# A change to a kernel

A Trainium2 kernel in raw Bass. Each change is traced through the code before it is run; then its result is given, and at the end why.

## The inputs

The reference program's inputs, by name, type and shape:

~~~text
x: float32 [8, 56, 256]
ctx_2048: float32 [8, 1500, 256]
mask_BxS2_ff1: float32 [8, 1500]
L0_xattn_Wq: float32 [256, 2048]
L0_xattn_Wk: float32 [256, 512]
L0_xattn_Wv: float32 [256, 512]
L0_xattn_Wo: float32 [2048, 256]
L0_xattn_q_norm_w: float32 [128]
L0_xattn_k_norm_w: float32 [128]
L0_ffn_gate_w: float32 [256, 8]
L0_ffn_w_gate: float32 [8, 256, 176]
L0_ffn_w_up: float32 [8, 256, 176]
L0_ffn_w_down: float32 [8, 176, 256]
L0_ffn_sw_gate: float32 [256, 352]
L0_ffn_sw_up: float32 [256, 352]
L0_ffn_sw_down: float32 [352, 256]
L1_xattn_Wq: float32 [256, 256]
L1_xattn_bq: float32 [256]
L1_xattn_Wk: float32 [256, 256]
L1_xattn_bk: float32 [256]
L1_xattn_Wv: float32 [256, 256]
L1_xattn_bv: float32 [256]
L1_xattn_Wqf: float32 [64, 16]
L1_xattn_Wkf: float32 [64, 16]
L1_xattn_Wo: float32 [256, 256]
L1_xattn_bo: float32 [256]
L1_ffn_router_weight: float32 [8, 256]
L1_ffn_gate_up_proj: float32 [8, 352, 256]
L1_ffn_down_proj: float32 [8, 256, 176]
L1_ffn_sh_gate_w: float32 [704, 256]
L1_ffn_sh_up_w: float32 [704, 256]
L1_ffn_sh_down_w: float32 [256, 704]
L1_ffn_shared_gate_w: float32 [1, 256]
~~~

## The kernel

This version passes the check below. Parts that the changes do not touch are left out, as marked.

~~~python
# ... lines 1 to 3 stand in the diff
from concourse import mybir
F32 = mybir.dt.float32
F32R = mybir.dt.float32r
ALU = mybir.AluOpType
ACT = mybir.ActivationFunctionType
AX = mybir.AxisListType.X
B = 8
S = 56
D = 256
DC = D // 128
NTOK = B * S
TT = 4
TP = NTOK // TT
SK = 1500
KC = 3
CH = SK // KC
KT = 12
KP = SK // KT
TPC = KT // KC
NH = 16
HD = 128
G = 4
HG = NH // G
QG = HG * S
U = 2
QU = 2 * QG
NJ = NH * S // TP
HE = 16
FD = 64
FEAT = NH * FD
RV = HE + 1
NP = HE // 2
E = 8
# ... lines 37 to 42 left out
LN_EXP = "natural_log_exp_and_others"
LN_EPS = 1e-5
RMS_EPS = 1e-6
def wait(eng, sem, value):
    if isinstance(value, int) and value <= 0:
        return
    eng.wait_ge(sem, value)
def identity(nc, pool, tile, n, memset_done, ident_done):
    nc.gpsimd.memset(tile, 0.0).then_inc(memset_done, 1)
    pool.wait_ge(memset_done, 1)
# ... lines 53 to 61 stand in the diff
            self.nc.all_engine_barrier()
    def sb(self, name, shape, dt=F32):
        tile = self.ctx.enter_context(self.nc.sbuf_tensor(f"{self.name}_{name}", shape, dt))
        self.at[name] = self.nc.sbuf_base - math.prod(shape[1:]) * 4
        return tile
    def ps(self, name, shape):
        return self.ctx.enter_context(self.nc.psum_tensor(f"{self.name}_{name}", shape, F32))
    def sem(self, name):
        self.sems.append(self.nc.alloc_semaphore(f"{self.name}_{name}"))
        return self.sems[-1]
def mm3(nc, out, w_hi, w_lo, x_hi, x_lo, start, stop):
# ... lines 73 to 98 stand in the diff
        rstd = p.sb("rstd", [TP, TT])
        guess = p.sb("guess", [TP, TT])
        xnT = [p.sb(f"xnT{i}", [128, DC, NTOK], F32R) for i in range(2)]
        raw_q = p.sb("raw_q", [128, DC, 2 * HD])
# ... lines 103 to 117 stand in the diff
            "const_loaded", "fmap_set", "f_loaded", "f_hi_done", "f_split", "m_loaded", "set0", "zeros_set"))
# ... lines 119 to 121 left out
        t_hi, t_lo, k_done, ks_hi, ks_lo = (p.sem(s) for s in ("t_hi", "t_lo", "k_done", "ks_hi", "ks_lo"))
        v_done, v_set, v_mask = (p.sem(s) for s in ("v_done", "v_set", "v_mask"))
        feat_done, kp_low, kp_high, sums_done = (p.sem(s) for s in ("feat_done", "kp_low", "kp_high", "sums_done"))
        kv_taken, kv_turned, tmp_done, kv_done = (p.sem(s) for s in ("kv_taken", "kv_turned", "tmp_done", "kv_done"))
        x_loaded, stats_done, mv_done, var_done, guess_done, newton, xn_done, turned_done, x_hi, x_lo = (
            p.sem(s) for s in ("x_loaded", "stats_done", "mv_done", "var_done", "guess_done", "newton", "xn_done",
                               "turned_done", "x_hi", "x_lo"))
        a_loaded, a_hi, a_lo = (p.sem(s) for s in ("a_loaded", "a_hi", "a_lo"))
        q_loaded, q_hi, q_lo, nw_loaded, nw_done = (p.sem(s) for s in (
            "q_loaded", "q_hi", "q_lo", "nw_loaded", "nw_done"))
        proj_done, proj_free, sq_done, sq_hi, sq_lo, mean_done, mean_free, rs_done = (p.sem(s) for s in (
            "proj_done", "proj_free", "sq_done", "sq_hi", "sq_lo", "mean_done", "mean_free", "rs_done"))
# ... lines 134 to 143 stand in the diff
            return slice(n, n + 1) if isinstance(n, int) else bass.ds(n, 1)
# ... lines 145 to 159 left out
        def run_peeled(eng, step):
            step(0, True, False)
# ... lines 162 to 169 stand in the diff
                sp.dma_start(raw[:, c], src.rearrange("a (k p) n -> p (a k) n", p=128)).then_inc(loaded[c], 16)
# ... lines 171 to 195 left out
                load_heads(i)
# ... lines 197 to 204 stand in the diff
                for k in range(DC):
# ... lines 206 to 229 left out
            def add(i, g):
# ... lines 231 to 237 left out
                for t in range(g * GROUP, (g + 1) * GROUP):
                    for r in range(4):
                        for j in range(4):
                            h = 8 * (r // 2) + 2 * j + r % 2
                            last = nc.tensor.matmul(sums[32 * j:32 * j + RV, 0, r * FD:(r + 1) * FD],
                                                    vs[:, t % RING, h, :], kp[:, t % RING, h * FD:(h + 1) * FD],
# ... lines 244 to 255 stand in the diff
                        if c == 0:
# ... lines 257 to 269 left out
            def mean_square(h, k):
                wait(pe, sq_lo, h + 1)
                wait(pe, mean_free, h + 1)
                for half in (1, 0):
                    last = nc.tensor.matmul(mean[:, 0:NTOK], mean_mat[:], sq[half][:, k, :],
                                            start=(half == 1), stop=(half == 0))
# ... lines 276 to 297 stand in the diff
                            add(i, t // GROUP - 1)
# ... lines 299 to 310 stand in the diff
                    for k, h in queries_at(i, last, t, 0):
# ... lines 312 to 316 left out
            turn_x()
# ... lines 318 to 330 stand in the diff
                nc.scalar.activation(ct[0][:, c], raw[:, c], ACT.Copy).then_inc(t_hi, 1)
# ... lines 332 to 358 left out
                nc.scalar.activation(w[0][:], raw_a[:], ACT.Copy).then_inc(a_hi, 1)
# ... lines 360 to 366 stand in the diff
                nc.scalar.activation(work[:, n % 2, :], mean[:, 0:CH], ACT.Ln, bias=eps[:, 0:1]).then_inc(kmean_free, 1)
                act.wait_ge(kmean_free, n + 1)
                nc.scalar.activation(work[:, n % 2, :], work[:, n % 2, :], ACT.Exp, scale=-0.5, bias=zero[:, 0:1])\
                    .then_inc(krs_done, 1)
            def step(i, first, last):
                for t in range(KT):
# ... lines 373 to 379 left out
                    for which in keys_at(i, first, last, t):
# ... lines 381 to 387 stand in the diff
                    for k, h in queries_at(i, last, t, ROOT_AT[last]):
# ... lines 389 to 406 left out
            nc.scalar.activation(ct[0][:, 0, 0, :], raw[:, 0, 0, :], ACT.Copy).then_inc(first_hi, 1)
            nc.scalar.activation(ct[0][:, 0, 1, :], raw[:, 0, 1, :], ACT.Copy).then_inc(t_hi, 1)
# ... lines 409 to 415 stand in the diff
            nc.scalar.activation(rstd[:], rstd[:], ACT.Exp, scale=-0.5, bias=zero[0:TP, 0:1]).then_inc(guess_done, 1)
# ... lines 417 to 421 left out
            for c in range(DC):
                act.wait_ge(turned_done, c + 1)
                nc.scalar.activation(xnT[0][:, c, :], (proj, mean)[c][:, 0:NTOK], ACT.Copy).then_inc(x_hi, 1)
# ... lines 425 to 434 stand in the diff
                    wait(dve, ks_hi, 4 * (i * KC + c) + 2 * m + h + 1)
# ... lines 436 to 454 stand in the diff
# ... lines 455 to 459 left out
            def split_first_queries(half):
                dve.wait_ge(proj_free, NH + 1)
                for y in (slice(0, NH // 2), slice(NH // 2, NH)):
                    if half == 0:
                        nc.vector.tensor_scalar(q0[0][:, y], qT[:, y, 0:S], 1.0, None, ALU.mult).then_inc(q0_hi, 1)
                    else:
                        dve.wait_ge(q0_hi, 2)
                        nc.vector.tensor_tensor(q0[1][:, y], qT[:, y, 0:S], q0[0][:, y].bitcast(F32),
# ... lines 468 to 474 stand in the diff
            def sharpen():
                dve.wait_ge(guess_done, 2)
                nc.vector.tensor_tensor(guess[:], rstd[:], rstd[:], ALU.mult).then_inc(newton, 1)
# ... lines 478 to 484 left out
            def step(i, first, last):
                for t in range(KT):
# ... lines 487 to 490 left out
                    nc.vector.tensor_scalar(vs[:, t % RING, :, 0:HE],
                                            vals_ps[0:KP, t % 2, 0:D].rearrange("p (h e) -> p h e", e=HE),
                                            masks[:, one(context(i) * KT + t), 0], None, ALU.mult).then_inc(v_set, 1)
                    wait(dve, feat_done, 2 * m + 2)
# ... lines 495 to 501 stand in the diff
                    for which in keys_at(i, first, last, t):
                        keys(*which, (0,))
                    if last and t > FIRST_KEYS_AT:
                        key_normalise(t - FIRST_KEYS_AT - 1)
                    if last and t in (7, 8):
                        split_first_queries(t - 7)
                    for k, h in queries_at(i, last, t, SQUARE_AT):
# ... lines 509 to 511 left out
                    if first and t == 5:
                        dve.wait_ge(nw_loaded, 32)
                        nc.vector.scalar_tensor_tensor(nw[:, 2:3], nw[:, 0:1], HD ** -0.5, nw[:, 1:2],
                                                       ALU.mult, ALU.mult).then_inc(nw_done, 1)
# ... lines 516 to 522 stand in the diff
            nc.vector.tensor_tensor(ct[1][:, 0, 0, :], raw[:, 0, 0, :], ct[0][:, 0, 0, :].bitcast(F32),
# ... lines 524 to 537 left out
            for t in range(TT):
                nc.vector.tensor_scalar(xn[:, t, :], x[:, t, :], mv[:, t, 0:1], rstd[:, t:t + 1],
                                        ALU.subtract, ALU.mult).then_inc(xn_done, 1)
            dve.wait_ge(f_hi_done, 1)
# ... lines 542 to 548 stand in the diff
                nc.vector.tensor_tensor(xnT[1][:, c, :], (proj, mean)[c][:, 0:NTOK], xnT[0][:, c, :].bitcast(F32),
                                        ALU.subtract).then_inc((proj_free, mean_free)[c], 1)
# ... lines 551 to 563 stand in the diff
# ... lines 564 to 573 left out
            def key_low(n):
                pool.wait_ge(k_hi, n + 1)
                nc.gpsimd.tensor_tensor(kk[:, n // 2, 2 + n % 2, :], work[:, n % 2, :],
                                        kk[:, n // 2, n % 2, :].bitcast(F32), ALU.subtract).then_inc(k_lo, 1)
# ... lines 578 to 603 left out
            nc.gpsimd.tensor_tensor(ct[1][:, 0, 1, :], raw[:, 0, 1, :], ct[0][:, 0, 1, :].bitcast(F32),
                                    ALU.subtract).then_inc(t_lo, 1)
# ... lines 606 to 625 stand in the diff
        self.zero, self.scalar_first = zero, scalar_first
        self.stats = place(f"{name}_stats", [TP, TT, 6])
        self.mv = place(f"{name}_mv", [TP, TT, 2])
        self.var = place(f"{name}_var", [TP, TT])
        self.rstd = place(f"{name}_rstd", [TP, TT])
        self.tmp = place(f"{name}_tmp", [TP, TT])
        (self.stats_done, self.mv_done, self.seeded, self.newton, self.xn_done, self.turned_done, self.x_hi, self.x_lo,
         self.copied) = (p.sem(f"{name}_{s}") for s in (
            "stats_done", "mv_done", "seeded", "newton", "xn_done", "turned_done", "x_hi", "x_lo", "copied"))
# ... lines 635 to 682 left out
    def turn(self, pe, h):
        pe.wait_ge(self.xn_done, 2 * h + 2)
        for c in range(DC):
            for i in range(2):
                y = c * HT + i * TP
                last = self.nc.tensor.transpose(self.bank[:, 6, y:y + TP],
                                                self.scratch[:, 2 * h + i, c * 128:(c + 1) * 128], self.ident[0:TP, 0:TP])
        last.then_inc(self.turned_done, 1)
# ... lines 691 to 707 left out
    def __init__(self, nc, p, x, oT, oT_at, rz, wo_dram, pick, stacks, tiles, raw, o_high, bank, ident):
        self.nc, self.x, self.oT, self.rz, self.wo_dram, self.bank, self.ident = nc, x, oT, rz, wo_dram, bank, ident
        self.pick, self.stacks, self.wo, self.raw, self.o_high = pick, stacks, tiles, raw, o_high
        self.o_low = nc.alloc_sbuf_tensor_at("tail_o_low", [128, NH, NTOK], F32R, offset=oT_at)
        self.rz_turned, self.rz_hi, self.rz_lo, self.pick_done, self.pick_set = (p.sem(s) for s in (
            "rz_turned", "rz_hi", "rz_lo", "pick_done", "pick_set"))
        self.spread_done, self.scaled, self.o_hi, self.even_lo, self.odd_lo, self.out_done, self.added, self.wo_hi = (
            p.sem(s) for s in ("wo_spread", "wo_scaled", "o_hi", "even_lo", "odd_lo", "out_done", "out_added", "wo_hi"))
        self.last_lo = p.sem("last_lo")
        self.wo_loaded = [p.sem(f"wo_loaded{i}") for i in range(4)]
        self.wo_lo = [p.sem(f"wo_lo{i}") for i in range(4)]
# ... lines 719 to 727 left out
        nc, pick = self.nc, self.pick
# ... lines 729 to 731 left out
        for half in range(2):
# ... lines 733 to 854 left out
        self.nc, self.xnT, self.bank, self.before, self.ident, self.zero = nc, xnT, bank, before, ident, zero
# ... lines 856 to 890 left out
    def turn(self, pe, r):
        pe.wait_ge(self.route, self.first(r + 1))
        for i in range(2):
            last = self.nc.tensor.transpose(self.bank[0:E + 1, 7, 64 + i * TP:64 + (i + 1) * TP], self.comb[:, i, :],
                                            self.ident[0:TP, 0:TP])
        last.then_inc(self.comb_turned, 1)
# ... lines 897 to 966 left out
        self.nc, self.x, self.xn, self.norms, self.router, self.bank, self.zero = nc, x, xn, norms, router, bank, zero
        u = UNITS[1]
        raw = {}
        for name, shape in (("gate", [128, DC, u]), ("up", [128, DC, u]), ("down", [128, BLOCKS[1], D])):
# ... lines 971 to 1011 left out
        u, whole, first = UNITS[1], UNITS[1] // 128, BLOCKS[0]
# ... lines 1013 to 1025 left out
        rows, cut = self.member[low:low + E + 1, 0:u], self.member[low:low + E, 0:u]
# ... lines 1027 to 1145 left out
class Readout:
    def __init__(self, nc, p, place, kv, x, xnT, norm, bank, ident, zero):
        self.nc, self.kv, self.x, self.xnT, self.norm, self.bank, self.ident, self.zero = (
            nc, kv, x, xnT, norm, bank, ident, zero)
# ... lines 1150 to 1165 left out
        self.wo = at("lin_wo", [128, DC, D])
        self.den = at("den", [S, 4, NH])
        self.qT = at("lin_qT", [128, DC, HT])
# ... lines 1169 to 1234 left out
    def turn(self, pe, h, pair):
        nc = self.nc
        pe.wait_ge(self.att_done, 2 * h + pair + 1)
        for i in range(2):
            for c in range(DC):
                y = c * HT + pair * TP + i * S
                last = nc.tensor.transpose(self.bank[:, 4 + h, y:y + S], self.att[:, 2 * pair + i, c * 128:(c + 1) * 128],
                                           self.ident[0:S, 0:S])
        if pair == 1:
            last.then_inc(self.t_done, 1)
# ... lines 1245 to 1278 left out
        src = self.bank[:, 4 + h, 0:DC * HT].rearrange("p (c n) -> p c n", n=HT)
# ... lines 1280 to 1290 left out
    def add(self, dve, h):
        y = slice(2 * h, 2 * h + 2)
        dve.wait_ge(self.bo_added, h + 1)
        dve.wait_ge(self.y_done, h + 1)
# ... lines 1295 to 1322 stand in the diff
        k_full, k_hi, k_lo = (p.sem(s) for s in ("k_full", "k_hi", "k_lo"))
        ring_full, ring_free = p.sem("ring_full"), p.sem("ring_free")
        nmx_done, exp_done, rz_done = (p.sem(s) for s in ("nmx_done", "exp_done", "rz_done"))
        pT_hi, pv_done, cs_hi, cs_lo = (p.sem(s) for s in ("pT_hi", "pv_done", "cs_hi", "cs_lo"))
        out_full, out_free, zsum_done = p.sem("out_full"), p.sem("out_free"), p.sem("zsum_done")
        tail = Phase(nc, ctx, "tail")
        after_ct = Places(nc, "after_ct", held["ct0"])
# ... lines 1330 to 1336 stand in the diff
        o_high = after_kk("o_high", [128, TT, NH, TP], F32R)
# ... lines 1338 to 1360 stand in the diff
        block = ctx.enter_context(nc.Block())
        NE = 3 + KC
        NS = 2 * KC
# ... lines 1364 to 1375 stand in the diff
                    y = slice(c * CH, (c + 1) * CH)
                    src = ctxT_dram[bass.ds(b, 1), :, y] if not isinstance(b, int) else ctxT_dram[b:b + 1, :, y]
                    sp.dma_start(raw_t[:, c], src.rearrange("a (k p) n -> p (a k) n", p=128)).then_inc(t_loaded[c], 16)
            def load_n(b):
                for half in range(2):
                    wait(sp, n_lo, (b - 1) * KT + (half + 1) * (KT // 2))
                    rows = slice(half * (SK // 2), (half + 1) * (SK // 2))
# ... lines 1383 to 1389 stand in the diff
                load_t(b)
# ... lines 1391 to 1411 left out
                    .then_inc(stored, 16)
# ... lines 1413 to 1418 stand in the diff
                if part == 0:
# ... lines 1420 to 1435 left out
            def output(b, u, ahead=NS):
# ... lines 1437 to 1439 left out
                for gi in range(2):
                    w = slice((2 * u + gi) * HD, (2 * u + gi + 1) * HD)
                    x = slice(gi * QG, (gi + 1) * QG)
                    for i in range(DC):
# ... lines 1444 to 1463 stand in the diff
                        wait(pe, exp_done, (2 * b + u) * NE + 3 + t // TPC + 1)
                    wait(pe, ring_free, (2 * b + u) * NR + NSC + t - 2)
                    for j in range(4):
                        last = nc.tensor.transpose(ring[0:KP, t % 3, j * TP:(j + 1) * TP],
                                                   pr[:, j, t * KP:(t + 1) * KP], ident[0:TP, 0:TP])
                    last.then_inc(ring_full, 1)
# ... lines 1470 to 1476 left out
                for t in range(KT):
# ... lines 1478 to 1493 left out
                    if closing and t == 5:
                        pe.wait_ge(rz_done, B)
                        pe.wait_ge(out_free, 2 * B - 1)
# ... lines 1497 to 1512 stand in the diff
            batch(B - 1, False, True)
# ... lines 1514 to 1522 left out
            for n in range(POSITIONS):
# ... lines 1524 to 1566 left out
                for h in range(H):
# ... lines 1568 to 1570 left out
                    if r == 13 and h == 1:
                        ln3.turn(pe, 1)
# ... lines 1573 to 1578 stand in the diff
                wait(act, proj_done, (2 * b - 2) * NS + 2 * (c + 1))
# ... lines 1580 to 1627 left out
            def batch(b, last):
                exponentials(b, 0)
# ... lines 1630 to 1637 stand in the diff
            batch(B - 1, True)
# ... lines 1639 to 1649 left out
            for n in range(POSITIONS):
# ... lines 1651 to 1676 left out
                for h in range(H):
# ... lines 1678 to 1691 left out
                    if r == 14 and h == 1:
# ... lines 1693 to 1698 stand in the diff
                nc.vector.tensor_tensor(ct[1][x], raw_t[x], ct[0][x].bitcast(F32), ALU.subtract).then_inc(t_lo, 1)
# ... lines 1700 to 1739 left out
            def scores(b, u, before):
                for j in range(4):
# ... lines 1742 to 1751 left out
# ... lines 1752 to 1757 stand in the diff
# ... lines 1758 to 1785 left out
# ... lines 1786 to 1801 stand in the diff
            batch(B - 1, False, True)
# ... lines 1803 to 1819 left out
            for n in range(POSITIONS):
# ... lines 1821 to 1904 left out
                if n in (48, POSITIONS - 1):
# ... lines 1906 to 1911 stand in the diff
# ... lines 1912 to 1925 left out
            def batch(b, last):
                for part, i in SEQ:
                    key_step(b, 1, part, i)
                if not last:
                    for s, (part, i) in enumerate(SEQ):
                        key_step(b + 1, 0, part, i)
                        for t in N_AFTER.get(s, ()):
                            split_n(b + 1, t)
            wo.set_pick(pool)
            pool.wait_ge(wo.pick_done, 4)
# ... lines 1936 to 1941 stand in the diff
# ... lines 1942 to 1975 left out
HT = 2 * TP
I32 = mybir.dt.int32
RSQRT_BITS = 1597463007.0
def build(nc, a, out):
    with ExitStack() as ctx:
        p = Phase(nc, ctx, "all")
        ident = p.sb("ident", [128, 128])
        kv = p.sb("kv", [128, B, NP, RV])
        qT = p.sb("qT", [128, NH, NTOK])
        rz = p.sb("rz", [TP, B * NJ])
        pick = p.sb("pick", [128, B * NJ], F32R)
        stacks = [p.sb(f"stack{i}", [128, TP], F32R) for i in range(2)]
        h = Phase(nc, ctx, "attention")
        wk = [h.sb(f"wk{i}", [128, DC, G * HD], F32R) for i in range(2)]
        wv = [h.sb(f"wv{i}", [128, DC, G * HD], F32R) for i in range(2)]
        ct = [h.sb(f"ct{i}", [128, KC, DC, CH], F32R) for i in range(2)]
# ... lines 1992 to 1999 stand in the diff
    from concourse.bass_utils import run_bass_kernel_spmd
# ... lines 2001 to 2035 left out
~~~

## The check

Each version is built for the chip and then run in the instruction-level simulator with its race detector on. The run must end, and the outputs must be finite and agree with the reference within bounds. A version can fail by a data race, a semaphore race, a deadlock, NaN or inf, wrong values, a read of memory that it has not written, or a refusal by the build. The simulator fills memory that was never written with NaN and refuses most reads of bytes that still belong to an earlier tile.

## Change 1, to the kernel above

~~~diff
--- before.py
+++ after.py
@@ -1,3 +1,4 @@
+import collections
 import math
 from contextlib import ExitStack
 import concourse.bass as bass
@@ -53,9 +54,10 @@
     nc.gpsimd.affine_select(out=tile, in_=tile, compare_op=ALU.not_equal, fill=1.0, base=0,
                             pattern=[[-1, n]], channel_multiplier=1).then_inc(ident_done, 1)
 class Phase:
-    def __init__(self, nc, ctx, name):
+    def __init__(self, nc, ctx, name, clears=True):
         self.nc, self.ctx, self.name, self.sems, self.at = nc, ctx, name, [], {}
-        ctx.callback(self.clear)
+        if clears:
+            ctx.callback(self.clear)
     def clear(self):
         if self.sems:
             self.nc.clear_and_free_semaphores(self.sems)
@@ -73,26 +75,34 @@
     nc.tensor.matmul(out, w_lo, x_hi, start=start, stop=False, skip_group_check=True)
     nc.tensor.matmul(out, w_hi, x_lo, start=False, stop=False, skip_group_check=True)
     return nc.tensor.matmul(out, w_hi, x_hi, start=False, stop=stop, skip_group_check=True)
-def sums_and_queries(nc, kv, qT, q0, raw, ct, kk, wk0, wv0, a, ident):
+class Places:
+    def __init__(self, nc, name, start, phase="tail"):
+        self.nc, self.name, self.end, self.phase = nc, name, -(-start // 32) * 32, phase
+    def __call__(self, name, shape, dt=F32):
+        tile = self.nc.alloc_sbuf_tensor_at(f"{self.phase}_{name}", shape, dt, offset=self.end)
+        self.end += -(-math.prod(shape[1:]) * 4 // 32) * 32
+        return tile
+Sums = collections.namedtuple("Sums", "n_loaded k_lo q0_lo kmean_free v_set kv_done turn read_blocks spent")
+def sums_and_queries(nc, n_loaded, kv, qT, q0, raw, ct, kk, wk0, wv0, raw_n, raw_n_at, shared, a, ident):
     with ExitStack() as ctx:
-        p = Phase(nc, ctx, "kvs")
+        p = Phase(nc, ctx, "kvs", False)
+        over_n = Places(nc, "over_n", raw_n_at, "kvs")
+        bv, sums_sb, tmp, eps, mean_mat, z = shared
         wk = [p.sb(f"wk{i}", [128, DC, D], F32R) for i in range(2)]
         wv = [p.sb(f"wv{i}", [128, DC, D], F32R) for i in range(2)]
-        raw_w = p.sb("raw_w", [128, 2, DC, D])
+        raw_w = over_n("raw_w", [128, 2, DC, D])
         fmap = p.sb("fmap", [128, D])
         f2 = p.sb("f2", [128, 2, D], F32R)
         bk = p.sb("bk", [128, DC])
-        bv = p.sb("bv", [128, NP, 2, HE])
         zero = p.sb("zero", [128, 1])
         masks = p.sb("masks", [KP, B * KT, 1])
         ks = kk
         vs = p.sb("vs", [KP, RING, NH, RV])
         kp = p.sb("kp", [KP, RING, FEAT])
-        sums_sb = p.sb("sums_sb", [128, 4 * FD])
-        tmp = p.sb("tmp", [128, NP, HE])
         zeros = p.sb("zeros", [KP, NH, 1])
-        x = p.sb("x", [TP, TT, D])
-        xn = p.sb("xn", [TP, TT, D])
+        x = over_n("x", [TP, TT, D])
+        xn = over_n("xn", [TP, TT, D])
+        assert over_n.end <= raw_n_at + KT * D * 4
         stats = p.sb("stats", [TP, TT, 6])
         mv = p.sb("mv", [TP, TT, 2])
         var = p.sb("var", [TP, TT])
@@ -103,15 +113,13 @@
         wq = [p.sb(f"wq{i}", [128, DC, 2 * HD], F32R) for i in range(2)]
         raw_a = p.sb("raw_a", [128, DC, G * HD])
         nw = p.sb("nw", [128, 3])
-        eps = p.sb("eps", [128, 1])
-        mean_mat = p.sb("mean_mat", [128, 128], F32R)
         work = p.sb("work", [128, 2, CH])
         sq = [p.sb(f"sq{i}", [128, 2, NTOK], F32R) for i in range(2)]
         keys_ps = p.ps("keys_ps", [128, 512])
+        proj = p.ps("proj", [128, 512])
+        sums = p.ps("sums", [128, 2, 4 * FD])
+        feat = p.ps("feat", [128, 2, 512])
         vals_ps = p.ps("vals_ps", [128, 2, 512])
-        feat = p.ps("feat", [128, 2, 512])
-        sums = p.ps("sums", [128, 2, 4 * FD])
-        proj = p.ps("proj", [128, 512])
         mean = p.ps("mean", [128, 512])
         w_loaded, w_hi, w_lo = p.sem("w_loaded"), p.sem("w_hi"), p.sem("w_lo")
         const_loaded, fmap_set, f_loaded, f_hi_done, f_split, m_loaded, set0, zeros_set = (p.sem(s) for s in (
@@ -134,10 +142,9 @@
         kproj_done, ksq_done, kmean_done, kmean_free, krs_done, k_full, k_hi, k_lo, q0_hi, q0_lo = (
             p.sem(s) for s in ("kproj_done", "ksq_done", "kmean_done", "kmean_free", "krs_done", "k_full", "k_hi",
                                "k_lo", "q0_hi", "q0_lo"))
-        block = ctx.enter_context(nc.Block())
         NG = KT // GROUP
         SQUARE_AT, MEAN_AT, ROOT_AT = 1, 2, {False: 3, True: 2}
-        FIRST_KEYS_AT, NK = 6, 2 * KC
+        FIRST_KEYS_AT, NK = 5, 2 * KC
         def context(i):
             return i + 1 if not isinstance(i, int) else (i + 1) % B
         def one(n):
@@ -162,8 +169,26 @@
             with eng.Fori(1, B - 1) as i:
                 step(i, False, False)
             step(B - 1, False, True)
-        @block.sync
-        def _(sp):
+        def turn(pe, i):
+            wait(pe, kv_taken, 4 * (i + 1))
+            for n in range(2):
+                last = nc.tensor.transpose(sums[:, 1, n * 128:(n + 1) * 128], sums_sb[:, n * 128:(n + 1) * 128],
+                                           ident[:])
+            last.then_inc(kv_turned, 1)
+        def read_blocks(dve, i):
+            wait(dve, kv_turned, i + 1)
+            src = sums[:, 1, :].rearrange("p (h n) -> p h n", n=32)
+            to = kv[:, one(context(i))].rearrange("p a h n -> p (a h) n")
+            for n in range(2):
+                r = slice(64 * n, 64 * (n + 1))
+                nc.vector.tensor_tensor(tmp[r], bv[r, :, n, :], src[r, :, HE:RV].to_broadcast([64, NP, HE]),
+                                        ALU.mult).then_inc(tmp_done, 1)
+                nc.vector.tensor_copy(to[r, :, HE], src[r, :, HE]).then_inc(kv_done, 1)
+            for n in range(2):
+                r = slice(64 * n, 64 * (n + 1))
+                wait(dve, tmp_done, 2 * i + n + 1)
+                nc.vector.tensor_tensor(to[r, :, 0:HE], tmp[r], src[r, :, 0:HE], ALU.add).then_inc(kv_done, 1)
+        def sync(sp):
             def load(i, c):
                 wait(sp, t_lo, (i - 1) * KC + c + 1)
                 src = a["ctxT"][one(context(i)), :, c * CH:(c + 1) * CH]
@@ -197,8 +222,14 @@
             for c in range(KC):
                 load(B - 1, c)
             load_heads(B - 1)
-        @block.tensor
-        def _(pe):
+            sp.wait_ge(w_lo, 2)
+            sp.wait_ge(turned_done, DC)
+            for half in range(2):
+                rows = slice(half * (SK // 2), (half + 1) * (SK // 2))
+                sp.dma_start(raw_n[:, half], a["ctx"][0:1, rows, :].rearrange("a (j p) c -> p (a j) c", p=KP))\
+                    .then_inc(n_loaded[half], 16)
+            sp.wait_ge(t_lo, B * KC)
+        def tensor(pe):
             def keys(i, c, m):
                 wait(pe, t_lo, i * KC + c + 1)
                 wait(pe, ks_lo, 4 * (i * KC + c) + 2 * m)
@@ -244,12 +275,6 @@
                                                     start=(t == 0 and r == 0), stop=(t == KT - 1 and r == 3),
                                                     skip_group_check=True)
                 last.then_inc(sums_done, 1)
-            def turn(i):
-                wait(pe, kv_taken, 4 * (i + 1))
-                for n in range(2):
-                    last = nc.tensor.transpose(sums[:, 1, n * 128:(n + 1) * 128], sums_sb[:, n * 128:(n + 1) * 128],
-                                               ident[:])
-                last.then_inc(kv_turned, 1)
             def turn_x():
                 for c, bank in enumerate((proj, mean)):
                     for t in range(TT):
@@ -276,22 +301,27 @@
                 last.then_inc(mean_done, 1)
             def key_project(n):
                 if n == 0:
+                    pe.wait_ge(ks_lo, 4 * B * KC)
+                if n == 1:
                     pe.wait_ge(proj_free, NH + 1)
-                    pe.wait_ge(ks_lo, 4 * B * KC)
                 wait(pe, k_full, n - 1)
                 c, y = n // 2, slice(n % 2 * HD, (n % 2 + 1) * HD)
                 for d in range(DC):
-                    last = mm3(nc, (proj, keys_ps)[n % 2][:, 0:CH], wk0[0][:, d, y], wk0[1][:, d, y],
+                    last = mm3(nc, (keys_ps, proj)[n % 2][:, 0:CH], wk0[0][:, d, y], wk0[1][:, d, y],
                                ct[0][:, c, d, :], ct[1][:, c, d, :], d == 0, d == DC - 1)
                 last.then_inc(kproj_done, 1)
             def key_mean(n):
                 pe.wait_ge(ksq_done, n + 1)
                 wait(pe, kmean_free, n)
+                if n == 0:
+                    pe.wait_ge(mean_free, NH + 1)
                 nc.tensor.matmul(mean[:, 0:CH], mean_mat[:].bitcast(F32), work[:, n % 2, :],
                                  start=True, stop=True).then_inc(kmean_done, 1)
             def step(i, first, last):
                 for t in range(KT):
                     values(i, t)
+                    if last and t == KT - 1:
+                        key_mean(NK - 1)
                     features(i, t)
                     if t % GROUP == GROUP - 1:
                         if t >= GROUP:
@@ -299,12 +329,12 @@
                         elif not first:
                             add(i - 1, NG - 1)
                     if t == 4 and not first:
-                        turn(i - 1)
+                        turn(pe, i - 1)
                     for which in keys_at(i, first, last, t):
                         keys(*which)
-                    if last and t > FIRST_KEYS_AT:
+                    if last and FIRST_KEYS_AT < t < KT - 1:
                         key_mean(t - FIRST_KEYS_AT - 1)
-                    if last and t >= FIRST_KEYS_AT:
+                    if last and FIRST_KEYS_AT <= t < KT - 1:
                         key_project(t - FIRST_KEYS_AT)
                     for k, h in queries_at(i, last, t, MEAN_AT):
                         mean_square(h, k)
@@ -318,13 +348,10 @@
             keys(0, 0, 1)
             pe.wait_ge(w_lo, 2)
             pe.wait_ge(f_split, 1)
-            pe.wait_ge(set0, 5)
+            pe.wait_ge(set0, 7)
             run_peeled(pe, step)
             add(B - 1, NG - 1)
-            key_mean(NK - 1)
-            turn(B - 1)
-        @block.scalar
-        def _(act):
+        def scalar(act):
             def split(i, c):
                 wait(act, loaded[c], 16 * (i + 1))
                 wait(act, v_done, (i - 1) * KT + TPC * (c + 1))
@@ -360,7 +387,7 @@
             def key_square(n):
                 act.wait_ge(kproj_done, n + 1)
                 wait(act, k_lo, n - 1)
-                nc.scalar.activation(work[:, n % 2, :], (proj, keys_ps)[n % 2][:, 0:CH], ACT.Square,
+                nc.scalar.activation(work[:, n % 2, :], (keys_ps, proj)[n % 2][:, 0:CH], ACT.Square,
                                      bias=zero[:, 0:1]).then_inc(ksq_done, 1)
             def key_root(n):
                 act.wait_ge(kmean_done, n + 1)
@@ -381,7 +408,7 @@
                         keys(*which)
                     if last and t > FIRST_KEYS_AT:
                         key_root(t - FIRST_KEYS_AT - 1)
-                    if last and t >= FIRST_KEYS_AT:
+                    if last and FIRST_KEYS_AT <= t < KT - 1:
                         key_square(t - FIRST_KEYS_AT)
                     for k, h in queries_at(i, last, t, SQUARE_AT):
                         square(h, k)
@@ -409,7 +436,7 @@
             act.wait_ge(w_loaded, 32)
             for n, w in enumerate((wk, wv)):
                 nc.scalar.activation(w[0][:], raw_w[:, n], ACT.Copy).then_inc(w_hi, 1)
-            act.wait_ge(set0, 5)
+            act.wait_ge(set0, 7)
             act.wait_ge(var_done, 1)
             nc.scalar.activation(rstd[:], var[:], ACT.Ln, bias=zero[0:TP, 0:1]).then_inc(guess_done, 1)
             act.wait_ge(guess_done, 1)
@@ -425,10 +452,7 @@
             keys(0, 0, 1)
             run_peeled(act, step)
             take_sums(B - 1)
-            key_root(NK - 1)
-            act.wait_ge(kv_taken, 4 * B)
-        @block.vector
-        def _(dve):
+        def vector(dve):
             def keys(i, c, m, halves):
                 for h in halves:
                     y = slice(64 * h, 64 * (h + 1))
@@ -436,19 +460,6 @@
                     nc.vector.scalar_tensor_tensor(ks[64:128, c, 2 * m + h, :], keys_ps[y, 0:CH],
                                                    bk[y, m:m + 1], ks[0:64, c, 2 * m + h, :].bitcast(F32),
                                                    ALU.add, ALU.subtract).then_inc(ks_lo, 1)
-            def read_blocks(i):
-                wait(dve, kv_turned, i + 1)
-                src = sums[:, 1, :].rearrange("p (h n) -> p h n", n=32)
-                to = kv[:, one(context(i))].rearrange("p a h n -> p (a h) n")
-                for n in range(2):
-                    r = slice(64 * n, 64 * (n + 1))
-                    nc.vector.tensor_tensor(tmp[r], bv[r, :, n, :], src[r, :, HE:RV].to_broadcast([64, NP, HE]),
-                                            ALU.mult).then_inc(tmp_done, 1)
-                    nc.vector.tensor_copy(to[r, :, HE], src[r, :, HE]).then_inc(kv_done, 1)
-                for n in range(2):
-                    r = slice(64 * n, 64 * (n + 1))
-                    wait(dve, tmp_done, 2 * i + n + 1)
-                    nc.vector.tensor_tensor(to[r, :, 0:HE], tmp[r], src[r, :, 0:HE], ALU.add).then_inc(kv_done, 1)
             def round_square(h, k):
                 wait(dve, sq_done, h + 1)
                 nc.vector.tensor_copy(sq[0][:, k, :], work[:, k, 0:NTOK]).then_inc(sq_hi, 1)
@@ -468,7 +479,7 @@
                                                 ALU.subtract).then_inc(q0_lo, 1)
             def key_normalise(n):
                 dve.wait_ge(krs_done, n + 1)
-                nc.vector.tensor_tensor(work[:, n % 2, :], (proj, keys_ps)[n % 2][:, 0:CH], work[:, n % 2, :],
+                nc.vector.tensor_tensor(work[:, n % 2, :], (keys_ps, proj)[n % 2][:, 0:CH], work[:, n % 2, :],
                                         ALU.mult).then_inc(k_full, 1)
                 dve.wait_ge(k_full, n + 1)
                 nc.vector.tensor_copy(kk[:, n // 2, n % 2, :], work[:, n % 2, :]).then_inc(k_hi, 1)
@@ -495,7 +506,7 @@
                     nc.vector.tensor_scalar(kp[:, t % RING, 512:1024], feat[0:KP, 1, :], 0.0, None,
                                             ALU.max).then_inc(kp_high, 1)
                     if t == 4 and not first:
-                        read_blocks(i - 1)
+                        read_blocks(dve, i - 1)
                     if t > 0 or not first:
                         for which in keys_at(i, first, last, t - 1) if t > 0 else [(i, 1, 0)]:
                             keys(*which, (1,))
@@ -516,7 +527,9 @@
                         dve.wait_ge(nw_done, 1)
             nc.vector.memset(sums_sb[:], 0.0).then_inc(set0, 1)
             nc.vector.memset(zero[:], 0.0).then_inc(set0, 1)
-            nc.vector.memset(eps[:], RMS_EPS).then_inc(set0, 1)
+            nc.vector.memset(eps[:, 0:1], RMS_EPS).then_inc(set0, 1)
+            nc.vector.memset(eps[:, 1:2], 0.0).then_inc(set0, 1)
+            nc.vector.memset(z[:], 0.0).then_inc(set0, 1)
             nc.vector.memset(mean_mat[:].bitcast(F32), 1.0 / HD).then_inc(set0, 1)
             nc.vector.memset(f2[64:128, 1, :].bitcast(F32), 0.0).then_inc(set0, 1)
             dve.wait_ge(first_hi, 1)
@@ -542,7 +555,7 @@
             nc.vector.tensor_tensor(f2[0:64, 1, :], fmap[0:64, :], f2[0:64, 0, :].bitcast(F32),
                                     ALU.subtract).then_inc(f_split, 1)
             dve.wait_ge(const_loaded, 32)
-            dve.wait_ge(set0, 5)
+            dve.wait_ge(set0, 7)
             keys(0, 0, 0, (0, 1))
             for c in range(DC):
                 dve.wait_ge(x_hi, c + 1)
@@ -551,13 +564,7 @@
             keys(0, 0, 1, (0, 1))
             dve.wait_ge(m_loaded, 16)
             run_peeled(dve, step)
-            key_normalise(NK - 1)
-            read_blocks(B - 1)
-            dve.wait_ge(q0_lo, 2)
-            dve.wait_ge(kv_done, 4 * B)
-            dve.wait_ge(proj_free, NH + 1)
-        @block.gpsimd
-        def _(pool):
+        def gpsimd(pool):
             def split(i, c):
                 wait(pool, t_hi, i * KC + c + 1)
                 nc.gpsimd.tensor_tensor(ct[1][:, c], raw[:, c], ct[0][:, c].bitcast(F32), ALU.subtract).then_inc(t_lo, 1)
@@ -606,20 +613,17 @@
             split(0, 1)
             pool.wait_ge(m_loaded, 16)
             run_peeled(pool, step)
-            key_low(NK - 1)
-            pool.wait_ge(a_lo, 2)
-            pool.wait_ge(k_lo, NK)
+        numbers = [sem.num for sem in p.sems]
+        spent = range(numbers[0], numbers[-1] + 1)
+        assert numbers == list(spent)
+        for sem in p.sems:
+            nc.release_semaphore(sem)
+        done = Sums(n_loaded, k_lo, q0_lo, kmean_free, v_set, kv_done, turn, read_blocks, spent)
+        return (sync, tensor, scalar, vector, gpsimd), done
 H = 2
 HT = 2 * TP
 I32 = mybir.dt.int32
 RSQRT_BITS = 1597463007.0
-class Places:
-    def __init__(self, nc, name, start):
-        self.nc, self.name, self.end = nc, name, -(-start // 32) * 32
-    def __call__(self, name, shape, dt=F32):
-        tile = self.nc.alloc_sbuf_tensor_at(f"tail_{name}", shape, dt, offset=self.end)
-        self.end += -(-math.prod(shape[1:]) * 4 // 32) * 32
-        return tile
 class Norm:
     def __init__(self, nc, p, place, name, x, xnT, xn, scratch, bank, ident, zero, scalar_first):
         self.nc, self.x, self.xnT, self.xn, self.scratch, self.bank, self.ident = nc, x, xnT, xn, scratch, bank, ident
@@ -1295,28 +1299,25 @@
         self.nc.vector.tensor_tensor(self.x[:, y], self.x[:, y],
                                      self.bank[0:TP, 6, 0:2 * D].rearrange("p (t n) -> p t n", n=D), ALU.add)\
             .then_inc(self.added, 1)
-def attention_and_after(nc, a, out, ident, kv, qT, qT_at, rz, pick, stacks, held, wk, wv, raw_t, ct, kk, q):
+def attention_and_after(nc, a, out, ident, kv, qT, qT_at, rz, pick, stacks, held, wk, wv, raw_t, ct, kk, q,
+                        raw_n, shared, first, sums):
     ctx_dram, ctxT_dram = a["ctx"], a["ctxT"]
     with ExitStack() as ctx:
         p = Phase(nc, ctx, "att")
-        raw_n = p.sb("raw_n", [KP, 2, KT // 2, D])
+        eps, mean_mat, z = shared[3:]
         cn = [p.sb(f"cn{i}", [KP, KT, D], F32R) for i in range(2)]
         work = p.sb("work", [128, 2, CH])
         sq = [p.sb(f"sq{i}", [128, 2, CH], F32R) for i in range(2)]
-        mean_mat = p.sb("mean_mat", [128, 128], F32R)
         pr = p.sb("pr", [TP, 4, SK])
         mn = p.sb("mn", [TP, 4, KC])
         nmx = p.sb("nmx", [TP, 4])
-        z = p.sb("z", [TP, NJ, KC])
         zsum = p.sb("zsum", [TP, NJ])
         pT = [p.sb(f"pT{i}", [KP, 3, QU], F32R) for i in range(2)]
         cs = [p.sb(f"cs{i}", [128, DC, QU], F32R) for i in range(2)]
-        eps = p.sb("eps", [128, 2])
         bank = p.ps("bank", [128, 8, 512])
         proj, mean, ring, csum = bank[:, 0:2, :], bank[:, 2, :], bank[:, 3:6, :], bank[:, 6:8, :]
-        eps_set = p.sem("eps_set")
         t_loaded = [p.sem(f"t_loaded{c}") for c in range(KC)]
-        n_loaded = [p.sem(f"n_loaded{i}") for i in range(2)]
+        n_loaded = sums.n_loaded
         t_hi, t_lo, n_hi, n_lo, q_hi, q_lo = (p.sem(s) for s in ("t_hi", "t_lo", "n_hi", "n_lo", "q_hi", "q_lo"))
         proj_done, sq_done, sq_hi, sq_lo, mean_done, ln_done, rs_done = (p.sem(s) for s in (
             "proj_done", "sq_done", "sq_hi", "sq_lo", "mean_done", "ln_done", "rs_done"))
@@ -1330,7 +1331,7 @@
         after_kk = Places(nc, "after_kk", held["kk"])
         after_q = Places(nc, "after_q", held["kk"] + NH * NTOK * 4)
         after_wk, after_wv = Places(nc, "after_wk", held["wk0"]), Places(nc, "after_wv", held["wv0"])
-        after_raw, after_sq = Places(nc, "after_raw", p.at["raw_n"]), Places(nc, "after_sq", p.at["sq0"])
+        after_raw, after_sq = Places(nc, "after_raw", held["raw_n"]), Places(nc, "after_sq", p.at["sq0"])
         over_ct, over_kk = Places(nc, "over_ct", held["ct0"]), Places(nc, "over_kk", held["kk"])
         upper = Places(nc, "upper", p.at["cn0"])
         wo_tiles = [after_ct(f"wo{i}", [128, NH, D], F32R) for i in range(2)]
@@ -1338,23 +1339,23 @@
         wo_raw = [after_raw(f"wo_raw{i}", [128, NH // 4, D]) for i in range(3)] + [after_sq("wo_raw3", [128, NH // 4, D])]
         member = after_wk("member", [128, E * EU + 128], F32R)
         x, xnT = after_wv("x", [TP, TT, D]), after_wv("xnT", [128, DC, NTOK])
-        over_raw = Places(nc, "over_raw", p.at["raw_n"])
+        over_raw = Places(nc, "over_raw", held["raw_n"])
         xn = [over_raw(f"xn{i}", [128, DC, NTOK], F32R) for i in range(2)]
         scratch = over_kk("scratch", [TP, TT, D])
         combT = over_kk("combT", [128, H, HT], F32R)
         before, zero = after_ct("before", [128, E, E]), after_ct("zero", [128, 1])
         zero_set, order_set, halves_set, x_loaded, stored = (tail.sem(s) for s in (
             "zero_set", "order_set", "halves_set", "x_loaded", "stored"))
+        wo = AttentionOutput(nc, tail, x, qT, qT_at, rz, a["wo0"], pick, stacks, wo_tiles, wo_raw, o_high, bank, ident)
         ln1, ln2, ln3 = (Norm(nc, tail, after_ct, f"ln{i}", x, xnT, xn, scratch, bank, ident, zero, i == 1) for i in (1, 2, 3))
         router = Router(nc, tail, after_q, xnT, combT, bank, before, ident, zero)
         moe = Experts(nc, tail, upper, over_ct, over_kk, x, xn, (ln1, ln3), router, member, bank, zero)
-        wo = AttentionOutput(nc, tail, x, qT, qT_at, rz, a["wo0"], pick, stacks, wo_tiles, wo_raw, o_high, bank, ident)
         lin = Readout(nc, tail, after_ct, kv, x, xnT, ln2, bank, ident, zero)
         lin_at = Places(nc, "over_q", qT_at)
         lin.place(lin_at)
         assert lin_at.end <= qT_at + NH * NTOK * 4 and after_q.end <= held["q1"] + NH * S * 4
         assert after_ct.end <= held["raw_t"] + KC * DC * CH * 4 and over_ct.end <= held["ct0"] + 2 * NH * D * 4
-        assert upper.end <= p.at["eps"] and over_kk.end <= held["kk"] + NH * NTOK * 4
+        assert upper.end <= p.at["cs1"] + DC * QU * 4 and over_kk.end <= held["kk"] + NH * NTOK * 4
         room = (wo.out_done, TT)
         second = a["gate1"], a["up1"], a["down1"]
         KEYS = (2 * B - 1) * 2 * KC
@@ -1364,12 +1365,13 @@
         NSC = 4 * KC
         NR = NSC + KT
         PIECES = DC * KC
-        FIRST_ROWS = ((), range(0, 3), range(3, 6), range(6, KT))
+        FIRST_ROWS = (range(0, 3), range(3, 6), range(6, 9), range(9, KT))
         SEQ = [(0, 0), (0, 1), (1, 0), (1, 1), (0, 2), (0, 3), (1, 2), (1, 3), (0, 4), (0, 5), (1, 4), (1, 5)]
         SPLIT_AT = {2: 0, 4: 1, 5: 2, 8: 3, 9: 4, 11: 5}
         WEIGHTS_AT = (0, 1, 9, 10)
         @block.sync
         def _(sp):
+            first[0](sp)
             def load_t(b):
                 wait(sp, t_lo, (b - 1) * PIECES)
                 for c in range(KC):
@@ -1383,7 +1385,6 @@
                     src = ctx_dram[bass.ds(b, 1), rows, :] if not isinstance(b, int) else ctx_dram[b:b + 1, rows, :]
                     sp.dma_start(raw_n[:, half], src.rearrange("a (j p) c -> p (a j) c", p=KP))\
                         .then_inc(n_loaded[half], 16)
-            load_n(0)
             load_t(1)
             load_n(1)
             with sp.Fori(2, B) as b:
@@ -1413,6 +1414,7 @@
             sp.wait_ge(stored, 16 * H)
         @block.tensor
         def _(pe):
+            first[1](pe)
             def key_step(b, u, part, i):
                 n = (2 * b + u - 1) * NS + i
                 c, g = i // 2, 2 * u + i % 2
@@ -1444,20 +1446,30 @@
                         last = mm3(nc, mean[:, x], wv[0][:, i, w], wv[1][:, i, w],
                                    cs[0][:, i, x], cs[1][:, i, x], i == 0, i == DC - 1)
                 last.then_inc(out_full, 1)
-            def scores(b, u):
+            def scores(b, u, starts=False):
                 for j in range(4):
                     gi = j // 2
                     for c in range(KC):
                         r = (2 * b + u) * NR + j * KC + c
                         if j % 2 == 0:
                             wait(pe, k_lo, (2 * b + u - 1) * NS + 2 * c + gi + 1)
+                        if j % 2 == 0 and starts:
+                            pe.wait_ge(sums.k_lo, 2 * c + gi + 1)
                         if u == 0 and j == 0 and c == 0:
                             wait(pe, q_lo, 2 * b)
+                            if starts:
+                                pe.wait_ge(sums.q0_lo, 2)
+                                pe.wait_ge(sums.v_set, B * KT)
                         wait(pe, ring_free, r - 2)
                         h = 8 * u + 2 * j
                         mm3(nc, ring[0:TP, c, 0:CH], q[0][:, h:h + 2, :], q[1][:, h:h + 2, :],
                             kk[:, c, gi, :], kk[:, c, 2 + gi, :],
                             True, True).then_inc(ring_full, 1)
+                    if starts and j == 1:
+                        sums.turn(pe, B - 1)
+                if starts:
+                    pe.wait_ge(sums.kv_done, 4 * B)
+                    pe.wait_ge(sums.kmean_free, NS)
             def unit(b, u, keys, before, closing=False):
                 def turn(t):
                     if t % TPC == 0:
@@ -1497,16 +1509,15 @@
                         wo.turn_sums(pe, 1)
                     if closing and t == 9:
                         wo.spread(pe, B - 1)
-            def batch(b, first, last):
-                scores(b, 0)
-                unit(b, 0, (b, 1), None if first else (b - 1, 1))
+            def batch(b, starts, last):
+                scores(b, 0, starts)
+                unit(b, 0, (b, 1), None if starts else (b - 1, 1))
                 scores(b, 1)
                 if last:
                     pe.wait_ge(rz_done, B - 1)
                     pe.wait_ge(k_full, KEYS)
                     wo.turn_sums(pe, 0)
                 unit(b, 1, None if last else (b + 1, 0), (b, 0), last)
-            pe.wait_ge(eps_set, 4)
             batch(0, True, False)
             with pe.Fori(1, B - 1) as b:
                 batch(b, False, False)
@@ -1573,6 +1584,7 @@
                         router.logits(pe, 3, ln3)
         @block.scalar
         def _(act):
+            first[2](act)
             def split_t(b, n):
                 c, d = n // DC, n % DC
                 wait(act, t_loaded[c], 16 * b)
@@ -1630,8 +1642,7 @@
                 unit(b, 0, (b, 1), None if last else b + 1)
                 exponentials(b, 1)
                 unit(b, 1, None if last else (b + 1, 0), None, last)
-            nc.scalar.preload_act_table_set(LN_EXP)
-            act.wait_ge(eps_set, 4)
+            act.wait_ge(sums.k_lo, NS)
             batch(0, False)
             with act.Fori(1, B - 1) as b:
                 batch(b, False)
@@ -1693,6 +1704,7 @@
                         router.exponentials(act, 3)
         @block.vector
         def _(dve):
+            first[3](dve)
             def split_t(b, n):
                 wait(dve, t_hi, (b - 1) * PIECES + n + 1)
                 x = (slice(None), n // DC, n % DC)
@@ -1752,6 +1764,8 @@
                     if u == 0 and not before:
                         for t in FIRST_ROWS[j]:
                             split_n(b, t)
+                        if j == 2:
+                            sums.read_blocks(dve, B - 1)
                 if before:
                     split_sums(*before)
             def unit(b, u, keys, pieces, before, last=False):
@@ -1786,16 +1800,12 @@
                 if u == 1 and keys:
                     for t in range(KT - 3, KT):
                         split_n(keys[0], t)
-            def batch(b, first, last):
-                before = None if first else (b - 1, 1)
+            def batch(b, starts, last):
+                before = None if starts else (b - 1, 1)
                 scores(b, 0, before)
                 unit(b, 0, (b, 1), None if last else b + 1, before)
                 scores(b, 1, (b, 0))
                 unit(b, 1, None if last else (b + 1, 0), None, (b, 0), last)
-            nc.vector.memset(eps[:, 0:1], RMS_EPS).then_inc(eps_set, 1)
-            nc.vector.memset(eps[:, 1:2], 0.0).then_inc(eps_set, 1)
-            nc.vector.memset(mean_mat[:].bitcast(F32), 1.0 / HD).then_inc(eps_set, 1)
-            nc.vector.memset(z[:], 0.0).then_inc(eps_set, 1)
             batch(0, True, False)
             with dve.Fori(1, B - 1) as b:
                 batch(b, False, False)
@@ -1906,6 +1916,7 @@
                     moe.add(dve, 2 + (n > 48))
         @block.gpsimd
         def _(pool):
+            first[4](pool)
             def key_step(b, u, part, i):
                 n = (2 * b + u - 1) * NS + i
                 c, gi = i // 2, i % 2
@@ -1936,6 +1947,12 @@
             for t in range(KT):
                 split_n(0, t)
             batch(0, False)
+            pool.wait_ge(pv_done, 1)
+            pool.wait_ge(exp_done, 1)
+            pool.wait_ge(ring_free, NSC + 1)
+            for c in range(KC):
+                pool.wait_ge(t_loaded[c], 16)
+            nc.gpsimd.sem_clear(sums.spent)
             with pool.Fori(1, B - 1) as b:
                 batch(b, False)
             batch(B - 1, True)
@@ -1992,8 +2009,13 @@
         raw_t = h.sb("raw_t", [128, KC, DC, CH])
         kk = h.sb("kk", [128, KC, 4, CH], F32R)
         q = [h.sb(f"q{i}", [128, NH, S], F32R) for i in range(2)]
-        sums_and_queries(nc, kv, qT, q, raw_t, ct, kk, wk, wv, a, ident)
-        attention_and_after(nc, a, out, ident, kv, qT, p.at["qT"], rz, pick, stacks, h.at, wk, wv, raw_t, ct, kk, q)
+        raw_n = h.sb("raw_n", [KP, 2, KT // 2, D])
+        shared = (h.sb("bv", [128, NP, 2, HE]), h.sb("sums_sb", [128, 4 * FD]), h.sb("tmp", [128, NP, HE]),
+                  h.sb("eps", [128, 2]), h.sb("mean_mat", [128, 128], F32R), h.sb("z", [TP, NJ, KC]))
+        n_loaded = [h.sem(f"n_loaded{i}") for i in range(2)]
+        first, sums = sums_and_queries(nc, n_loaded, kv, qT, q, raw_t, ct, kk, wk, wv, raw_n, h.at["raw_n"], shared, a, ident)
+        attention_and_after(nc, a, out, ident, kv, qT, p.at["qT"], rz, pick, stacks, h.at, wk, wv, raw_t, ct, kk, q,
+                            raw_n, shared, first, sums)
 def kernel(**inputs):
     import numpy as np
     from concourse import bacc
~~~

### Trace

1. The hunks in order.
- Import of `collections`. `Phase` gets `clears`. `Places` moves up.
- `raw_w`, `x`, `xn` now lie over `raw_n`. `bv`, `sums_sb`, `tmp`, `eps`, `mean_mat`, `z` become shared.
- PSUM order in the first phase changes to keys_ps 0, proj 1, sums 2, feat 3-4, vals 5-6, mean 7.
- The first phase's Block disappears, and `FIRST_KEYS_AT` goes from 6 to 5.
- `turn` and `read_blocks` are hoisted. SP loads `raw_n` after `w_lo` and `turned_done`.
- `key_project`, `key_square` and `key_normalise` swap keys_ps and proj. `key_mean(NK - 1)` moves to t = 11, before `features`.
- `set0` waits go from 5 to 7. The tails with their waits (`a_lo`, `k_lo`, `q0_lo`, `kv_done`, `proj_free`, `kv_taken`) leave.
- The first-phase semaphores are released, and GpSimd clears them after batch 0.
- Attention starts in the same streams, with waits on `sums.*`. `FIRST_ROWS` shifts and `wo` is built earlier.

2. `set0` count: memsets of sums_sb, zero, eps 0:1, eps 1:2, z, mean_mat, f2 make 7. PE, ScalarE and VectorE wait for 7. The old `eps_set` waits of 4 covered eps (2), mean_mat and z, and all four are now in `set0`. This closes.

3. Space over raw_n: raw_w is 2·2·256·4 = 4096 bytes, x is 4·256·4 = 4096, xn 4096, in total 12288. The assert allows KT·D·4 = 12288. The tiles before raw_n in `h` and `p` have sizes that are multiples of 32 (ct 12000, kk 24000, kv 4352, stacks 448), so the round-up adds nothing if the base is aligned. It fits exactly.

4. Can the raw_n DMA land on bytes still read? `sp.wait_ge(w_lo, 2)` follows the low split of both weights, and `turned_done` reaching DC follows the transposes of xn, which follow the reads of x. Closed.

5. PSUM handover. Scores write ring, banks 3-5, which are feat and vals 0. PE waits `sums.v_set` at B·KT = 96, and its own `add` follows the kp increments that read feat. `turn` writes bank 2 and PE waits `kv_done` 32 before the unit. keys_ps and proj are last read by VectorE before `k_lo` 6, which PE waits for at j = 2, c = 2. Mean, bank 7, is covered by `kmean_free` 6. No conflict found.

6. SBUF handover. cn0 starts over wk, wv, fmap and f2. VectorE writes it in `FIRST_ROWS[0]`, in `scores`. The lines around its ring wait are left out, but ring_full comes from PE after its last `values` and `features`, and PE completes matmuls in order. ScalarE's `zero` lies in row 11 of cn0 (bytes 11296 to 11328), written at j = 3, after `k_lo` 6. The remaining overlap depends on RING, which is not printed, and is left.

7. The clear. PE's last waits on spent semaphores precede pv_done 1. ScalarE's `sums.k_lo` wait precedes exp_done 1. SP's `t_lo` wait precedes the t_loaded DMAs. `ring_free` at NSC + 1 = 13 lies past the VectorE `read_blocks` if VectorE does that release, a line not shown. Number reuse depends on the allocator, also not shown.

8. Now `FIRST_KEYS_AT` = 5. `key_normalise(t - FIRST_KEYS_AT - 1)` in the last step gives t = 6..11 → n = 0..5. Earlier it was t = 7..11 → n = 0..4 with n = 5 after the loop. It writes `kk[:, n // 2, n % 2, :]`, and `ks = kk`. So the question is whether every feature read of chunk n // 2 is over by then.

9. Chunk use: TPC = 4, and `v_done` at TPC·(c + 1) releases chunk c of ct, so row tile t belongs to chunk t // 4. kp of tile t pairs with vs of tile t in `add`, so the features of tile t come from ks chunk t // 4. The body of `features` is left out, but this pairing fixes it. Chunk 2 serves t = 8, 9, 10, 11.
- n = 0, 1 write chunk 0 at t = 6, 7: tiles 0-3 are done.
- n = 2 writes chunk 1 at t = 8: VectorE has waited `feat_done` 2m + 2 for tile 8, so tile 7 is done. Safe.
- n = 3 at t = 9: safe.
- n = 4 writes chunk 2, slot 0, at t = 10: only the features of tile 10 are known done. Tile 11 is not.
- n = 5 at t = 11: its `feat_done` wait covers tile 11. Safe.

10. Old schedule for comparison: n = 4 ran at t = 11, after `wait(dve, feat_done, 2 * m + 2)` for tile 11. That was the exact margin, and the constant removes it.

11. Could another wait hold n = 4 back until `features(B - 1, 11)`? VectorE waits `krs_done` 5, from ScalarE `key_root(4)` at its t = 10, which waits `kmean_done` 5, from PE `key_mean(4)`. PE runs `key_mean(t - 6)` at t = 10, before the t = 11 trip. So the chain ends one trip before `features(11)`.

12. Could PE be held so that the order is at least definite? In t = 11 PE issues `values`, `key_mean(5)`, then `features(11)`. `key_mean(5)` waits `ksq_done` 6 and `kmean_free` 5; `key_square(5)` waits `k_lo` 4. None of these names key 4's copy, which is followed by `k_hi` 5 and `k_lo` 5. `key_project(5)` waits `k_full` 4. So the VectorE copy into `kk[:, 2, 0, :]` and the PE read of ks chunk 2, columns 375:500, have no order. Even if ordered, the read would get normalised keys instead of the hi/lo feature source.

13. GpSimd's `key_low(4)` writes `kk[:, 2, 2, :]` after `k_hi` 5, a slot that tile 11 also reads. Its printed wait does not cover tile 11 either.

14. Also `key_project(0)` at t = 5 waits `ks_lo` 4·8·3 = 96. This needs all ks halves issued by VectorE without PE going past t = 5. The `keys_at` schedule is left out; VectorE issues half 1 of trip t − 1 in trip t, after waiting for features of t, which PE issues before `key_project`. This closes if the last keys come by t = 4.

15. Weighing: the handover and the clear hold in the printed lines as far as shown. The overwrite of chunk 2 at t = 10 is unordered with the features of tile 11 on every schedule, and occurs before any attention work. The detector should report an SBUF race between the VectorE or GpSimd write of kk and the PE read. Wrong values would be the second symptom. The residual doubt is the unseen body of `features`.

Verdict before the run: it fails with a data race (chance of passing: 17 in 100).

### Result

The version failed with a data race.

~~~text
RaceCondition: Single-core race (core 0)
READ(attention_kk) without proper synchronization with prior op WRITE(attention_kk) which is DVE instruction #405, but this READ is only synchronized with DVE instructions through #401.
Prior Instruction I-8340 : DVE TensorCopy wait:S[kvs_k_full]>=5 out=[dt.float32r@attention_kk_set+4000:[[6000, 128], [1, 500]]] in=[dt.float32@kvs_work_set:[[1000, 128], [1, 500]]]  update:S[kvs_k_hi]++1
Current Instruction I-1901 :  PE Matmult wait:S[kvs_kp_low]>=95 out=[dt.float32@kvs_feat_set:[[1024, 125], [1, 256]]] in=[dt.float32r@kvs_f2_set+256:[[512, 128], [1, 256]], dt.float32r@attention_kk_set+4375:[[6000, 128], [1, 125]]] start_tensor_calc=True stop_tensor_calc=False tile_size=(128, 128) tile_position=(0, 0) 
~~~

## Trying a fix

Step 10 of the trace found this fault. VectorE's TensorCopy #405, waiting on `kvs_k_full` 5, is `key_normalise(4)`; the unordered Matmult reads 4375 = 4000 + 375, chunk 2's tile 11. The copy must wait for its chunk's last `feat_done`; Pool's `key_low` follows through `k_hi`.

~~~diff
--- before.py
+++ after.py
@@ -482,4 +482,5 @@
                 nc.vector.tensor_tensor(work[:, n % 2, :], (keys_ps, proj)[n % 2][:, 0:CH], work[:, n % 2, :],
                                         ALU.mult).then_inc(k_full, 1)
+                dve.wait_ge(feat_done, 2 * ((B - 1) * KT + TPC * (n // 2 + 1)))
                 dve.wait_ge(k_full, n + 1)
                 nc.vector.tensor_copy(kk[:, n // 2, n % 2, :], work[:, n % 2, :]).then_inc(k_hi, 1)
~~~

Key 4 now waits for `feat_done` 192, so its copy follows tile 11's reads. The new risk is deadlock: PE reaches those features through `key_mean(5)`, which needs `key_square(5)` and hence `k_lo` 4, while the features need `kp_low` 95; none needs key 4's copy. The other keys' counts, 176, 184 and 192, are already awaited by then. The handover and the semaphore clear, which this run never reached, remain the main doubt. Chance of passing: 72 in 100.

The patched version passed the check.

The patch cures the fault: the run ends without a race or deadlock, though it was not made on a chip. It was step 9 that first named the fault; step 10 names the margin that was lost. The count of 192 rests on `m`, whose line is left out, and the claim that nothing on the way to those features needs key 4's copy rests on the left-out body of `features`; the pass bears both out. Key 4's copy, and so `key_low(4)`, no longer overlaps tile 11's features; the shift to t = 10 otherwise stays. For the other keys the wait adds no order. The handover and the clear passed too, but were not tested alone.

## Why change 1 failed

The rule is the Trainium skill's big-picture page: engines synchronise only through semaphores, and unsynced access to the same memory is a real hazard. Before the change, the `feat_done` wait of t = 11 stood ahead of key 4's copy and protected the key source. A chip would be harmed too: tile 11 could be computed from normalised keys.

The trace in hindsight. The verdict was right. Steps 8 to 12 decided it. One phrase of step 12 is false: "Even if ordered, the read would get normalised keys". That holds only if the write comes first; ordered read-first, as in the patched version, the read gets its source. Step 15's "before any attention work" is too broad: the last printed wait ahead of SP's `load_t(1)` is the first phase's `t_lo` 24, which nothing ties to key 4, so that load may come before the overwrite. For SP, the fix's "never reached" is too broad in the same way. Steps 9 and 13 rested on the left-out body of `features`; the message confirms step 9's mapping for tile 11, slot 0. Step 13's slot 2 read is named by no message; in the patched version `k_hi` 5 follows the tile 11 wait, so it is closed there. The doubts in steps 6, 7 and 14 lie in lines the patch leaves alone, and that version passed the simulator; on a chip they are not run.

To carry over. When a change moves a pipelined step to an earlier trip, check every buffer it reads or writes, under every name the buffer has, and recount which trip's wait had covered the last conflicting access to those bytes.
